# A change to a kernel

A Trainium2 kernel in raw Bass. Each change is traced through the code before it is run; then its result is given, and at the end why.

## The inputs

From the reference program:

~~~python
kernel_name = 'mk_flamingo_gated_d1_seqx_r2_4541a5'
~~~

The reference program's inputs, by name, type and shape:

~~~text
x: float32 [32, 224, 512]
ctx_768: float32 [32, 750, 384]
mask_BxS_bk0: bool [32, 224]
g_xattn: float32 [1]
g_ffn: float32 [1]
L0_xattn_Wq: float32 [512, 512]
L0_xattn_Wkv: float32 [1024, 384]
L0_ffn_w1: float32 [2048, 512]
L0_ffn_b1: float32 [2048]
L0_ffn_w2: float32 [512, 2048]
L0_ffn_b2: float32 [512]
~~~

## The kernel

This version passes the check below. Parts that the changes do not touch are left out, as marked.

~~~python
from contextlib import ExitStack
import concourse.bass as bass
from concourse import mybir
F32, F32R = mybir.dt.float32, mybir.dt.float32r
BF16, F16 = mybir.dt.bfloat16, mybir.dt.float16
I32, U8 = mybir.dt.int32, mybir.dt.uint8
ALU = mybir.AluOpType
ACT = mybir.ActivationFunctionType
AX = mybir.AxisListType
LN_EPS = 1e-5
RMS_EPS = 1e-5
CLIP = 1e-5
LEVELS = 127.0
ROUND = 12582912.0
HALF_BIAS = 1536.0
ROUND_HALF = ROUND + 0x6600
def gated_cross_attention_bit_ffn(nc, x, ctx_t, mask_row, mask_col, g_xattn, g_ffn,
                                  wq_t, wkv_t, w1_t, b1, w2_t, b2, out):
    B, S, D = x.shape
    C, M = ctx_t.shape[1], ctx_t.shape[2]
    F = w1_t.shape[1]
    H = 16
    HD = D // H
    SCALE = HD ** -0.5
    DC, CC, FC = D // 128, C // 128, F // 128
    NBLK = 4
    R = S // NBLK
    HPG = 128 // HD
    NG = H // HPG
    NP = H // 2
    PW = 2 * HD
    RP = 2 * R
    MJ = 6
    MC = M // MJ
    MH = MJ // 2
    BANK = 512
    SEGS = ((0, BANK), (BANK, M))
    QTR = 8
    NQ = B // QTR
    ROWS = B * S
    NT = ROWS // 128
    NX = 4
    FS = F // BANK
# ... lines 44 to 46 left out
    with outer:
        def sem(name):
            return outer.enter_context(nc.semaphore(name))
        def allocator(stack):
            return lambda name, shape, dt=F32: stack.enter_context(nc.sbuf_tensor(name, shape, dt))
        attn_d = nc.dram_tensor("attn_rows", [ROWS, D], F32, kind="Internal").ap()
        vmean_d = nc.dram_tensor("vmean_rows", [B, D], F32, kind="Internal").ap()
        x_flat = x.rearrange("b s d -> (b s) d")
        out_flat = out.rearrange("b s d -> (b s) d")
        psum = outer.enter_context(nc.psum_tensor("psum", [128, 8, BANK], F32))
        banks = psum[:].rearrange("p a b -> p (a b)")
        sb = allocator(outer)
# ... lines 59 to 64 left out
        sb = allocator(phase_a)
# ... lines 66 to 68 left out
        kind = sb("kind", [1, B + 1], I32)
# ... lines 70 to 72 left out
        wkv_h, wkv_l = sb("wkv_h", [128, CC, 2 * D], F32R), sb("wkv_l", [128, CC, 2 * D], F32R)
        wv = sb("wv", [128, CC, D])
        y = sb("y", [128, CC, M])
        y_h, y_l = sb("y_h", [128, CC, M], F32R), sb("y_l", [128, CC, M], F32R)
# ... lines 77 to 79 left out
        k_h, k_l = sb("k_h", [128, NG, M], F32R), sb("k_l", [128, NG, M], F32R)
# ... lines 81 to 85 left out
        x_rstd = sb("x_rstd", [R, 1])
        x_keep = sb("x_keep", [R, 1])
        xn_t = sb("xn_t", [128, DC * R])
        q_h, q_l = sb("q_h", [128, NG, HPG, R], F32R), sb("q_l", [128, NG, HPG, R], F32R)
        nmax = sb("nmax", [RP, NP])
        den = sb("den", [RP, NP])
        rden = sb("rden", [R, 2 * NP])
# ... lines 93 to 102 left out
        ps_score = [banks[:, 2 * BANK * i:2 * BANK * i + M] for i in range(2)]
        ps_v = [psum[0:MC, 4 + i, :] for i in range(2)]
# ... lines 105 to 108 left out
        ps_q = psum[:, 7, DC * R:DC * R + NG * R].rearrange("p (g n) -> p g n", g=NG)
# ... lines 110 to 116 left out
        a_yh, a_yl = sem("a_yh"), sem("a_yl")
        a_k, a_kh, a_kl = sem("a_k"), sem("a_kh"), sem("a_kl")
        a_v, a_va, a_vd = sem("a_v"), sem("a_va"), sem("a_vd")
        a_ys, a_vm, a_vme = sem("a_ys"), sem("a_vm"), sem("a_vme")
        a_vmd = sem("a_vmd")
        a_fill = [sem(f"a_fill{i}") for i in range(2)]
        own = {n: sem("own_" + n) for n in ("dve", "pool")}
        met = {n: sem("met_" + n) for n in ("PE", "Pool", "SP")}
        class Path:
            def __init__(self, slot, blocks):
                self.sems = []
                def new(name):
                    self.sems.append(sem(f"p{slot}_{name}"))
                    return self.sems[-1]
                self.slot, self.blocks = slot, blocks
                self.x, self.st = new("x"), new("st")
                self.mv, self.rstd, self.xn = new("mv"), new("rstd"), new("xn")
                self.xt, self.xe = new("xt"), new("xe")
                self.q, self.qh, self.ql = new("q"), new("qh"), new("ql")
                self.s, self.max, self.exp = new("s"), new("max"), new("exp")
                self.pt, self.pa, self.pd = new("pt"), new("pa"), new("pd")
                self.o, self.oe = new("o"), new("oe")
                self.rows, self.on = new("rows"), new("on")
                self.counts = dict(
                    sp=[(self.st, 16)] + [(self.x, 16)] * slot, pool=[(self.rstd, 1)],
                    act=[(self.xe, 1), (self.qh, HPG), (self.exp, NP), (self.pa, NP)],
                    dve=[(self.mv, 1), (self.xn, 1), (self.ql, HPG), (self.max, NP), (self.pd, NP), (self.oe, NG), (self.on, 1)],
                    pe=[(self.xt, 1), (self.q, 1), (self.s, NP), (self.pt, 2 * NP), (self.o, NG), (self.rows, 1)])
        last, rest = Path(0, 1), Path(1, NBLK - 1)
# ... lines 146 to 148 left out
        def wait(eng, s, value):
            if any(s is t for t in primed):
                value = value + 1
            if not isinstance(value, int) or value > 0:
                eng.wait_ge(s, value)
        class Chain:
            def __init__(self, eng, name):
                self.eng, self.sem, self.n = eng, own[name], 0
# ... lines 157 to 160 left out
            def end(self):
                self.eng.sem_clear(self.sem)
                self.n = 0
        def batch_kind(eng, b):
            return eng.value_load(kind[0:1, bass.ds(b, 1)])
        class Kinds:
            def __init__(self, eng):
                self.eng, self.next = eng, eng.alloc_register("next_kind_" + eng.engine.name)
                wait(eng, a_flag, 4)
                eng.load(self.next, kind[0:1, 0:1])
            def read_ahead(self, b):
                self.eng.load(self.next, kind[0:1, bass.ds(b + 1, 1)])
            def advance(self):
                self.kind = self.eng.snap(self.next)
        def skip(eng, counts, before):
            for s, n, blocks in counts:
                wait(eng, s, n * blocks * before)
                eng.sem_inc(s, n * blocks)
        def batch_paths(eng, name, b, kinds, shared, on_last, on_rest):
            def skip_rest():
                skip(eng, [(s, n, rest.blocks) for s, n in rest.counts[name]], b)
            with eng.If(kinds.kind > 0):
                on_last()
                with eng.If(kinds.kind > 1):
                    with eng.Fori(0, NBLK - 1) as k:
                        on_rest(eng.snap(b * (NBLK - 1) + k), k)
                with eng.Else():
                    skip_rest()
            with eng.Else():
                kinds.read_ahead(b)
                skip(eng, [(s, n, 1) for s, n in shared + last.counts[name]], b)
                skip_rest()
        def wait_alone(eng, *waits):
            for s, v in waits:
                wait(eng, s, v)
            eng.sem_inc(met[eng.engine.name], 1)
        def wait_both(eng, name, b):
            for p in (last, rest):
                s, n = dict(exp=(p.exp, NP), pa=(p.pa, NP), pd=(p.pd, NP), on=(p.on, 1))[name]
                wait(eng, s, n * p.blocks * b)
        def rows(t, b, k, n=1):
            return t[bass.ds(b * S + k * R, n * R), :]
        def one_row(t):
            return t.rearrange("(a n) -> a n", a=1)
        with nc.Block() as block:
            @block.sync
            def _(sp):
                def load_y(b):
                    sp.dma_start(y[:], ctx_t[bass.ds(b, 1)].rearrange("a (c p) m -> p (a c) m", p=128)).then_inc(a_y, 16)
                def load_x(p, b, k):
                    sp.dma_start(xa[:, p.slot, :], rows(x_flat, b, k)).then_inc(p.x, 16)
                def store(p, b, n, k):
                    wait(sp, p.on, n + 1)
                    sp.dma_start(rows(attn_d, b, k), attn[:, p.slot, :]).then_inc(p.st, 16)
# ... lines 215 to 229 left out
                def batch(b, more):
                    kinds.advance()
                    if more:
                        wait(sp, a_yl, CC * (b + 1))
                        load_y(b + 1)
                        wait_alone(sp, (last.x, 16 * (b + 1)))
                        wait_alone(sp, (last.xt, b + 1))
                        load_x(last, b + 1, NBLK - 1)
                    def on_last():
                        kinds.read_ahead(b)
                        store(last, b, b, NBLK - 1)
                    def on_rest(n, k):
                        wait_alone(sp, (rest.xt, n))
                        load_x(rest, b, k)
                        store(rest, b, n, k)
                    batch_paths(sp, "sp", b, kinds, [], on_last, on_rest)
                def fills(q):
                    wait(sp, a_vme, q + 1)
                    sp.dma_start(vmean_d[bass.ds(q * QTR, QTR), :], vmean[:]).then_inc(a_vmd, 16)
                    wait_alone(sp, (a_vmd, (q + 1) * 16))
                    with sp.Fori(0, QTR) as t:
                        b = sp.snap(q * QTR + t)
                        f = batch_kind(sp, b)
                        for i, (k, n) in enumerate(((NBLK - 1, 1), (0, NBLK - 1))):
                            with sp.If(f > i):
                                wait(sp, a_fill[i], 16 * b)
# ... lines 256 to 273 left out
            def _(pool):
# ... lines 275 to 283 left out
                def split_y(b):
                    for c in range(CC):
                        wait(pool, a_yh, CC * b + c + 1)
                        pool.tensor_tensor(y_l[:, c, :], y[:, c, :], y_h[:, c, :].bitcast(F32), ALU.subtract).then_inc(a_yl, 1)
                def rstd(p, n):
                    wait_alone(pool, (p.mv, n + 1))
                    ch.step(pool.tensor_scalar(x_var[:], x_mv[:, 1:2], 1.0, LN_EPS, ALU.mult, ALU.add))
                    pool.tensor_tensor(x_rstd[:], x_var[:], half[0:R, :], ALU.pow).then_inc(p.rstd, 1)
                    ch.end()
                def batch(b, more):
                    kinds.advance()
                    def next_y():
                        if more:
                            wait(pool, a_v, MJ * (b + 1))
                            split_y(b + 1)
                    def on_last():
                        kinds.read_ahead(b)
                        rstd(last, b)
                        next_y()
                    def on_rest(n, k):
                        rstd(rest, n)
                    batch_paths(pool, "pool", b, kinds, [], on_last, on_rest)
                    with pool.If(kinds.kind < 1):
                        next_y()
                wait(pool, a_const, 2)
                split_y(0)
                kinds = Kinds(pool)
# ... lines 311 to 314 left out
            def _(act):
                def split_y(b, c, at):
                    act.activation(y_h[:, c, :], y[:, c, :], ACT.Copy, accum_out=y_sum[:, c, at]).then_inc(a_yh, 1)
# ... lines 318 to 328 left out
                def turned(p, n):
                    wait(act, p.xt, n + 1)
                    act.activation(xn_t[:], ps_xt, ACT.Copy).then_inc(p.xe, 1)
                def heads(p, n):
                    wait(act, p.q, n + 1)
                    for i in range(HPG):
                        r = slice(HD * i, HD * i + HD)
                        act.activation(q_h[r, :, i, :], ps_q[r], ACT.Copy, scale=SCALE).then_inc(p.qh, 1)
                def attend(p, n, between):
                    n0 = act.snap(n * NP)
                    for i in range(NP + 2):
                        if i >= 2:
                            wait(act, p.pt, 2 * n0 + (2 * (i - 2) + 1))
                            act.activation(prob_t[:, i % 2, 0:MH, :].rearrange("p j n -> p (j n)"), ps_pt[0],
                                           ACT.Copy).then_inc(p.pa, 1)
                        if i < NP:
                            wait(act, p.max, n0 + (i + 1))
                            act.activation(prob[:, i % 3, :], ps_score[i % 2][0:RP, :], ACT.Exp,
                                           bias=nmax[:, i:i + 1], accum_out=den[:, i:i + 1]).then_inc(p.exp, 1)
                        between(i)
                def batch(b, more):
                    kinds.advance()
                    def next_y(c):
                        if more:
                            if c == 0:
                                wait(act, a_y, 16 * (b + 2))
                                wait(act, a_v, MJ * (b + 1))
                            split_y(b + 1, c, bass.ds(b + 1, 1))
                    def on_last():
                        for g in range(NG):
                            wait(act, a_k, NG * b + g + 1)
                            act.activation(k_h[:, g, :], ps_score[g % 2], ACT.Copy).then_inc(a_kh, 1)
                            if g == 2:
                                turned(last, b)
                        def evac_v(j):
                            wait(act, a_v, MJ * b + j + 1)
                            act.activation(v[:, j, :], ps_v[0], ACT.Copy).then_inc(a_va, 1)
                        evac_v(0)
                        kinds.read_ahead(b)
                        heads(last, b)
                        evac_v(2)
                        evac_v(4)
                        wait(act, last.rows, b)
                        wait(act, rest.rows, rest.blocks * b)
                        attend(last, b, lambda i: next_y(i // 2 - 1) if i in range(2, 2 + 2 * CC, 2) else None)
                    def on_rest(n, k):
                        turned(rest, n)
                        heads(rest, n)
                        wait(act, last.rows, b + 1)
                        wait(act, rest.rows, n)
                        attend(rest, n, lambda i: None)
                    batch_paths(act, "act", b, kinds, [(a_kh, NG), (a_va, MH)], on_last, on_rest)
                    if more:
                        with act.If(kinds.kind < 1):
                            for c in range(CC):
                                next_y(c)
                def mean_v(q):
                    wait(act, a_vm, q + 1)
                    wait(act, a_vmd, q * 16)
                    act.activation(vmean[:], ps_vm, ACT.Copy, scale=1.0 / M).then_inc(a_vme, 1)
                kinds = Kinds(act)
                with act.Fori(0, NQ - 1) as q:
                    with act.Fori(0, QTR) as t:
                        batch(act.snap(q * QTR + t), True)
# ... lines 393 to 398 left out
            def _(dve):
# ... lines 400 to 414 left out
                dve.scalar_tensor_tensor(out=kind[:, 0:B], in0=live_rest[:], scalar=2.0, in1=live[:, :, NBLK - 1],
                                         op0=ALU.mult, op1=ALU.max).then_inc(a_flag, 1)
                wait(dve, a_mcol, 1)
                kinds = Kinds(dve)
                wait(dve, a_zero, 2)
                def layer_norm(p, n, col):
                    x_rows = xa[:, p.slot, :]
                    ch.step(dve.bn_stats(x_stats[:], x_rows))
                    dve.bn_aggr(x_mv[:], x_stats[:]).then_inc(p.mv, 1)
                    wait(dve, p.rstd, n + 1)
                    ch.step(dve.tensor_tensor(x_keep[:], x_rstd[:], mcol[:, bass.ds(col, 1)], ALU.mult))
                    dve.tensor_scalar(x_rows, x_rows, x_mv[:, 0:1], x_keep[:], ALU.subtract, ALU.mult).then_inc(p.xn, 1)
                    ch.end()
                def heads(p, n):
                    for i in range(HPG):
                        r = slice(HD * i, HD * i + HD)
                        wait(dve, p.qh, HPG * n + i + 1)
                        dve.scalar_tensor_tensor(out=q_l[r, :, i, :], in0=ps_q[r], scalar=SCALE,
                                                 in1=q_h[r, :, i, :].bitcast(F32),
                                                 op0=ALU.mult, op1=ALU.subtract).then_inc(p.ql, 1)
                def attend(p, n, between):
                    n0 = dve.snap(n * NP)
                    for i in range(NP + 4):
                        if i < NP:
                            wait(dve, p.s, n0 + (i + 1))
                            dve.tensor_reduce(nmax[:, i:i + 1], ps_score[i % 2][0:RP, :], AX.X, ALU.max,
                                              negate=True).then_inc(p.max, 1)
                        if i >= 5 and i % 2:
                            g = (i - 5) // 2
                            wait(dve, p.o, NG * n + g + 1)
                            dve.tensor_copy(o_t[:, g, :], ps_o[:, g, :]).then_inc(p.oe, 1)
                        if 2 <= i < NP + 2:
                            wait(dve, p.pt, 2 * n0 + (2 * (i - 2) + 2))
                            dve.tensor_copy(prob_t[:, i % 2, MH:MJ, :].rearrange("p j n -> p (j n)"), ps_pt[1]).then_inc(p.pd, 1)
                        between(i)
# ... lines 450 to 454 left out
                                      rden[:].rearrange("p (e m a) -> p m e a", e=2, a=1).to_broadcast([R, NP, 2, HD]),
                                      ALU.mult).then_inc(p.on, 1)
                    ch.end()
                def batch(b):
                    kinds.advance()
                    def on_last():
                        wait(dve, last.x, 16 * (b + 1))
                        layer_norm(last, b, b * NBLK + NBLK - 1)
                        for g in range(NG):
                            wait(dve, a_kh, NG * b + g + 1)
                            dve.tensor_tensor(k_l[:, g, :], ps_score[g % 2], k_h[:, g, :].bitcast(F32), ALU.subtract).then_inc(a_kl, 1)
                        heads(last, b)
                        def evac_v(j):
                            wait(dve, a_v, MJ * b + j + 1)
                            dve.tensor_copy(v[:, j, :], ps_v[1]).then_inc(a_vd, 1)
                        kinds.read_ahead(b)
                        evac_v(1)
                        evac_v(3)
                        attend(last, b, lambda i: evac_v(MJ - 1) if i == 1 else None)
                    def on_rest(n, k):
                        wait(dve, rest.x, 16 * (n + 1))
                        layer_norm(rest, n, b * NBLK + k)
                        heads(rest, n)
                        attend(rest, n, lambda i: None)
                    batch_paths(dve, "dve", b, kinds, [(a_kl, NG), (a_vd, MH)], on_last, on_rest)
                with dve.Fori(0, NQ) as q:
                    with dve.Fori(0, QTR) as t:
                        batch(dve.snap(q * QTR + t))
                    wait(dve, a_yh, CC * QTR * (q + 1))
                    wait(dve, a_vm, q)
                    dve.tensor_copy(y_sum8[:], y_sum[:, :, bass.ds(q * QTR, QTR)]).then_inc(a_ys, 1)
            @block.tensor
            def _(pe):
                wait(pe, a_const, 2)
                wait(pe, a_wlo, 1)
                def split_product(out, h, l, rh, rl, first, last_, segs=None):
                    for n, (a, r) in enumerate(((h, rh), (h, rl), (l, rh))):
                        for s0, s1 in segs or ((None, None),):
                            mm = pe.matmul(out[:, s0:s1], a, r[:, s0:s1], start=first and n == 0, stop=last_ and n == 2)
                    return mm
                def turn(p, n):
                    wait_alone(pe, (p.xn, n + 1))
                    for c in range(DC):
                        mm = pe.transpose(ps_xt[:, R * c:R * c + R], xa[:, p.slot, 128 * c:128 * c + 128], ident[0:R, 0:R])
                    mm.then_inc(p.xt, 1)
                def query(p, n):
                    wait(pe, p.xe, n + 1)
                    for g in range(NG):
                        for c in range(DC):
                            mm = pe.matmul(ps_q[:, g, :], wq_s[:, c, 128 * g:128 * g + 128], xn_t[:, R * c:R * c + R],
                                           start=(c == 0), stop=(c == DC - 1))
                    mm.then_inc(p.q, 1)
                def attend(p, n, between):
                    n0 = pe.snap(n * NP)
                    wait(pe, p.ql, HPG * (n + 1))
                    for i in range(NP + 4):
                        if i < NP:
                            if i >= 2:
                                wait(pe, p.exp, n0 + (i - 1))
                            g, e = i // 2, 2 * (i % 2)
                            qh = q_h[:, g, e:e + 2, :].rearrange("p e r -> p (e r)")
                            ql = q_l[:, g, e:e + 2, :].rearrange("p e r -> p (e r)")
                            split_product(ps_score[i % 2][0:RP], qh, ql, k_h[:, g, :], k_l[:, g, :],
                                          True, True, SEGS).then_inc(p.s, 1)
                        between(i)
                        if i >= 4 and i % 2 == 0:
                            g = (i - 4) // 2
                            wait(pe, p.pa, n0 + (2 * g + 2))
# ... lines 523 to 525 left out
                            for j in range(MJ):
                                for h in range(HPG):
                                    w = 128 * g + HD * h
                                    mm = pe.matmul(ps_o[HD * h:HD * h + HD, g, :], v[:, j, w:w + HD],
                                                   prob_t[:, h // 2, j, R * (h % 2):R * (h % 2) + R],
                                                   start=(j == 0), stop=(j == MJ - 1))
                            mm.then_inc(p.o, 1)
                        if i >= 5 and i % 2:
                            g = (i - 5) // 2
                            wait_alone(pe, (p.oe, NG * n + g + 1))
                            mm = pe.transpose(ps_rows[:, 128 * g:128 * g + 128], o_t[:, g, :], ident[:])
# ... lines 537 to 547 left out
                        mm = pe.matmul(ps_den[:, NP * e:NP * e + NP], ident[0:RP, R * e:R * e + R], den[:],
                                       start=True, stop=True)
                    mm.then_inc(p.rows, 1)
                def batch(b):
                    kinds.advance()
                    def project_v(j):
                        if j < 2:
                            wait_both(pe, ("pa", "pd")[j], b)
                        else:
                            wait(pe, a_vd if j % 2 else a_va, MH * b + j // 2)
                        for c in range(CC):
                            m = slice(MC * j, MC * j + MC)
                            mm = split_product(ps_v[j % 2], y_h[:, c, m], y_l[:, c, m],
                                               wkv_h[:, c, D:], wkv_l[:, c, D:], c == 0, c == CC - 1)
                        mm.then_inc(a_v, 1)
                    def on_last():
                        wait(pe, a_yl, CC * (b + 1))
                        wait_both(pe, "exp", b)
                        for g in range(NG):
                            if g >= 2:
                                wait(pe, a_kl, NG * b + g - 1)
                            if g == 3:
                                wait_both(pe, "on", b)
                                turn(last, b)
                            for c in range(CC):
                                w = slice(128 * g, 128 * g + 128)
                                mm = split_product(ps_score[g % 2], wkv_h[:, c, w], wkv_l[:, c, w],
                                                   y_h[:, c, :], y_l[:, c, :], c == 0, c == CC - 1, SEGS)
                            mm.then_inc(a_k, 1)
                        wait(pe, a_wlo, 2)
                        project_v(0)
                        kinds.read_ahead(b)
                        wait(pe, a_wqs, 1)
                        query(last, b)
                        for j in range(1, MJ - 1):
                            project_v(j)
                        wait(pe, a_kl, NG * (b + 1))
                        wait(pe, a_va, MH * (b + 1))
                        def last_chunk(i):
                            if i == 1:
                                project_v(MJ - 1)
                            if i == 2:
                                wait(pe, a_vd, MH * (b + 1))
                        attend(last, b, last_chunk)
                    def on_rest(n, k):
                        wait(pe, last.on, b + 1)
                        wait(pe, rest.on, n)
                        turn(rest, n)
                        query(rest, n)
                        attend(rest, n, lambda i: None)
                    batch_paths(pe, "pe", b, kinds, [(a_k, NG), (a_v, MJ)], on_last, on_rest)
                kinds = Kinds(pe)
                with pe.Fori(0, NQ) as q:
                    with pe.Fori(0, QTR) as t:
                        batch(pe.snap(q * QTR + t))
                    wait(pe, a_ys, q + 1)
                    wait(pe, last.on, QTR * (q + 1))
                    wait(pe, rest.on, rest.blocks * QTR * (q + 1))
                    for c in range(CC):
                        mm = pe.matmul(ps_vm, y_sum8[:, c, :], wv[:, c, :], start=(c == 0), stop=(c == CC - 1))
                    mm.then_inc(a_vm, 1)
                    wait(pe, a_vme, q + 1)
        phase_b = ExitStack()
        outer.enter_context(phase_b)
        sb = allocator(phase_b)
        w1_q = sb("w1_q", [128, DC, F], BF16)
# ... lines 614 to 674 left out
                def store(k, half_):
                    wait(sp, t_yo, k + 1)
                    sp.dma_start(out_flat[bass.ds(k * 128, 128), :], yo[:, half_, :]).then_inc(b_st[half_], 16)
# ... lines 678 to 867 left out
_LAUNCH = ("x", "ctx_t", "mask_row", "mask_col", "g_xattn", "g_ffn", "wq_t", "wkv_t", "w1_t", "b1", "w2_t", "b2")
def kernel(x, ctx_768, mask_BxS_bk0, g_xattn, g_ffn, L0_xattn_Wq, L0_xattn_Wkv,
# ... lines 870 to 882 left out
    for name in _LAUNCH:
        a = np.ascontiguousarray(laid_out[name])
        arrays["in_" + name] = a
        args.append(nc.dram_tensor("in_" + name, a.shape, mybir.dt.from_np(a.dtype), kind="ExternalInput").ap())
    out = nc.dram_tensor("out_rows", x.shape, F32, kind="ExternalOutput").ap()
# ... lines 888 to 891 left out
~~~

## The check

Each version is built for the chip and then run in the instruction-level simulator with its race detector on. The run must end, and the outputs must be finite and agree with the reference within bounds. A version can fail by a data race, a semaphore race, a deadlock, NaN or inf, wrong values, a read of memory that it has not written, or a refusal by the build. The simulator fills memory that was never written with NaN and refuses most reads of bytes that still belong to an earlier tile. The race detector takes semaphore waits and drains, with what follows from them, as order. Queue order serves between TensorE's matmuls and transposes, except in the row-tile case below; on another engine it does not order a compute instruction's write after an earlier compute instruction's read, whatever the distance. It also counts as data races, when nothing orders them, two engines on one PSUM bank and 32-partition quadrant, reads included; two matmuls from different row tiles of one tiling mode into one bank and quadrant; and two Pool instructions in which different Q7 cores both read or both write the same 16 partitions, the cores being counted from each operand's start partition. A wait on an engine's compute instruction covers its earlier compute instructions. Most reads of SBUF or PSUM bytes last written under another tensor's name are refused, padding included.

## Change 1, to the kernel above

~~~diff
--- before.py
+++ after.py
@@ -86,7 +86,7 @@
         x_rstd = sb("x_rstd", [R, 1])
         x_keep = sb("x_keep", [R, 1])
         xn_t = sb("xn_t", [128, DC * R])
-        q_h, q_l = sb("q_h", [128, NG, HPG, R], F32R), sb("q_l", [128, NG, HPG, R], F32R)
+        q_h, q_l = sb("q_h", [128, 2, NG, HPG, R], F32R), sb("q_l", [128, 2, NG, HPG, R], F32R)
         nmax = sb("nmax", [RP, NP])
         den = sb("den", [RP, NP])
         rden = sb("rden", [R, 2 * NP])
@@ -121,7 +121,7 @@
         a_vmd = sem("a_vmd")
         a_fill = [sem(f"a_fill{i}") for i in range(2)]
         own = {n: sem("own_" + n) for n in ("dve", "pool")}
-        met = {n: sem("met_" + n) for n in ("PE", "Pool", "SP")}
+        met = {n: sem("met_" + n) for n in ("PE", "Pool", "SP", "Activation")}
         class Path:
             def __init__(self, slot, blocks):
                 self.sems = []
@@ -161,8 +161,6 @@
             def end(self):
                 self.eng.sem_clear(self.sem)
                 self.n = 0
-        def batch_kind(eng, b):
-            return eng.value_load(kind[0:1, bass.ds(b, 1)])
         class Kinds:
             def __init__(self, eng):
                 self.eng, self.next = eng, eng.alloc_register("next_kind_" + eng.engine.name)
@@ -172,32 +170,34 @@
                 self.eng.load(self.next, kind[0:1, bass.ds(b + 1, 1)])
             def advance(self):
                 self.kind = self.eng.snap(self.next)
-        def skip(eng, counts, before):
-            for s, n, blocks in counts:
-                wait(eng, s, n * blocks * before)
-                eng.sem_inc(s, n * blocks)
-        def batch_paths(eng, name, b, kinds, shared, on_last, on_rest):
-            def skip_rest():
-                skip(eng, [(s, n, rest.blocks) for s, n in rest.counts[name]], b)
+        def skip(eng, counts):
+            for s, n, before in counts:
+                wait(eng, s, before)
+                eng.sem_inc(s, n)
+        def batch_paths(eng, name, b, kinds, shared, first, before_rest, on_rest, after_rest, no_rest, last_block, on_none):
+            def counts(p):
+                return [(s, n * p.blocks, n * p.blocks * b) for s, n in p.counts[name]]
             with eng.If(kinds.kind > 0):
-                on_last()
+                first()
                 with eng.If(kinds.kind > 1):
+                    before_rest()
                     with eng.Fori(0, NBLK - 1) as k:
                         on_rest(eng.snap(b * (NBLK - 1) + k), k)
+                    after_rest()
                 with eng.Else():
-                    skip_rest()
+                    no_rest()
+                    skip(eng, counts(rest))
+                last_block()
             with eng.Else():
                 kinds.read_ahead(b)
-                skip(eng, [(s, n, 1) for s, n in shared + last.counts[name]], b)
-                skip_rest()
+                skip(eng, shared + counts(last) + counts(rest))
+                on_none()
+        def nothing():
+            pass
         def wait_alone(eng, *waits):
             for s, v in waits:
                 wait(eng, s, v)
             eng.sem_inc(met[eng.engine.name], 1)
-        def wait_both(eng, name, b):
-            for p in (last, rest):
-                s, n = dict(exp=(p.exp, NP), pa=(p.pa, NP), pd=(p.pd, NP), on=(p.on, 1))[name]
-                wait(eng, s, n * p.blocks * b)
         def rows(t, b, k, n=1):
             return t[bass.ds(b * S + k * R, n * R), :]
         def one_row(t):
@@ -235,21 +235,19 @@
                         wait_alone(sp, (last.x, 16 * (b + 1)))
                         wait_alone(sp, (last.xt, b + 1))
                         load_x(last, b + 1, NBLK - 1)
-                    def on_last():
-                        kinds.read_ahead(b)
-                        store(last, b, b, NBLK - 1)
                     def on_rest(n, k):
                         wait_alone(sp, (rest.xt, n))
                         load_x(rest, b, k)
                         store(rest, b, n, k)
-                    batch_paths(sp, "sp", b, kinds, [], on_last, on_rest)
+                    batch_paths(sp, "sp", b, kinds, [], lambda: kinds.read_ahead(b), nothing, on_rest, nothing, nothing,
+                                lambda: store(last, b, b, NBLK - 1), nothing)
                 def fills(q):
                     wait(sp, a_vme, q + 1)
                     sp.dma_start(vmean_d[bass.ds(q * QTR, QTR), :], vmean[:]).then_inc(a_vmd, 16)
                     wait_alone(sp, (a_vmd, (q + 1) * 16))
                     with sp.Fori(0, QTR) as t:
                         b = sp.snap(q * QTR + t)
-                        f = batch_kind(sp, b)
+                        f = sp.value_load(kind[0:1, bass.ds(b, 1)])
                         for i, (k, n) in enumerate(((NBLK - 1, 1), (0, NBLK - 1))):
                             with sp.If(f > i):
                                 wait(sp, a_fill[i], 16 * b)
@@ -296,15 +294,12 @@
                         if more:
                             wait(pool, a_v, MJ * (b + 1))
                             split_y(b + 1)
-                    def on_last():
+                    def first():
                         kinds.read_ahead(b)
                         rstd(last, b)
-                        next_y()
                     def on_rest(n, k):
                         rstd(rest, n)
-                    batch_paths(pool, "pool", b, kinds, [], on_last, on_rest)
-                    with pool.If(kinds.kind < 1):
-                        next_y()
+                    batch_paths(pool, "pool", b, kinds, [], first, nothing, on_rest, nothing, nothing, next_y, next_y)
                 wait(pool, a_const, 2)
                 split_y(0)
                 kinds = Kinds(pool)
@@ -333,10 +328,10 @@
                     wait(act, p.q, n + 1)
                     for i in range(HPG):
                         r = slice(HD * i, HD * i + HD)
-                        act.activation(q_h[r, :, i, :], ps_q[r], ACT.Copy, scale=SCALE).then_inc(p.qh, 1)
-                def attend(p, n, between):
+                        act.activation(q_h[r, p.slot, :, i, :], ps_q[r], ACT.Copy, scale=SCALE).then_inc(p.qh, 1)
+                def attend(p, n, steps, between):
                     n0 = act.snap(n * NP)
-                    for i in range(NP + 2):
+                    for i in steps:
                         if i >= 2:
                             wait(act, p.pt, 2 * n0 + (2 * (i - 2) + 1))
                             act.activation(prob_t[:, i % 2, 0:MH, :].rearrange("p j n -> p (j n)"), ps_pt[0],
@@ -346,6 +341,9 @@
                             act.activation(prob[:, i % 3, :], ps_score[i % 2][0:RP, :], ACT.Exp,
                                            bias=nmax[:, i:i + 1], accum_out=den[:, i:i + 1]).then_inc(p.exp, 1)
                         between(i)
+                def k_hi(b, g):
+                    wait(act, a_k, NG * b + g + 1)
+                    act.activation(k_h[:, g, :], ps_score[g % 2], ACT.Copy).then_inc(a_kh, 1)
                 def batch(b, more):
                     kinds.advance()
                     def next_y(c):
@@ -354,12 +352,10 @@
                                 wait(act, a_y, 16 * (b + 2))
                                 wait(act, a_v, MJ * (b + 1))
                             split_y(b + 1, c, bass.ds(b + 1, 1))
-                    def on_last():
-                        for g in range(NG):
-                            wait(act, a_k, NG * b + g + 1)
-                            act.activation(k_h[:, g, :], ps_score[g % 2], ACT.Copy).then_inc(a_kh, 1)
-                            if g == 2:
-                                turned(last, b)
+                    def first():
+                        for g in range(2, NG):
+                            k_hi(b, g)
+                        turned(last, b)
                         def evac_v(j):
                             wait(act, a_v, MJ * b + j + 1)
                             act.activation(v[:, j, :], ps_v[0], ACT.Copy).then_inc(a_va, 1)
@@ -368,24 +364,36 @@
                         heads(last, b)
                         evac_v(2)
                         evac_v(4)
-                        wait(act, last.rows, b)
-                        wait(act, rest.rows, rest.blocks * b)
-                        attend(last, b, lambda i: next_y(i // 2 - 1) if i in range(2, 2 + 2 * CC, 2) else None)
                     def on_rest(n, k):
                         turned(rest, n)
                         heads(rest, n)
-                        wait(act, last.rows, b + 1)
+                        wait(act, last.rows, b)
                         wait(act, rest.rows, n)
-                        attend(rest, n, lambda i: None)
-                    batch_paths(act, "act", b, kinds, [(a_kh, NG), (a_va, MH)], on_last, on_rest)
-                    if more:
-                        with act.If(kinds.kind < 1):
+                        attend(rest, n, range(NP + 2), lambda i: None)
+                    def last_block():
+                        def between(i):
+                            if more and i in range(2, 2 + 2 * CC, 2):
+                                next_y(i // 2 - 1)
+                            if more and i == NP + 1:
+                                k_hi(b + 1, 0)
+                        wait(act, last.rows, b)
+                        attend(last, b, range(NP + 2), between)
+                        if more:
+                            k_hi(b + 1, 1)
+                    def on_none():
+                        if more:
                             for c in range(CC):
                                 next_y(c)
+                            for g in range(2):
+                                k_hi(b + 1, g)
+                    batch_paths(act, "act", b, kinds, [(a_kh, NG - 2, NG * b + 2), (a_va, MH, MH * b)], first, nothing, on_rest,
+                                lambda: wait_alone(act, (rest.rows, rest.blocks * (b + 1))), nothing, last_block, on_none)
                 def mean_v(q):
                     wait(act, a_vm, q + 1)
                     wait(act, a_vmd, q * 16)
                     act.activation(vmean[:], ps_vm, ACT.Copy, scale=1.0 / M).then_inc(a_vme, 1)
+                for g in range(2):
+                    k_hi(0, g)
                 kinds = Kinds(act)
                 with act.Fori(0, NQ - 1) as q:
                     with act.Fori(0, QTR) as t:
@@ -415,7 +423,6 @@
                 dve.scalar_tensor_tensor(out=kind[:, 0:B], in0=live_rest[:], scalar=2.0, in1=live[:, :, NBLK - 1],
                                          op0=ALU.mult, op1=ALU.max).then_inc(a_flag, 1)
                 wait(dve, a_mcol, 1)
-                kinds = Kinds(dve)
                 wait(dve, a_zero, 2)
                 def layer_norm(p, n, col):
                     x_rows = xa[:, p.slot, :]
@@ -429,20 +436,22 @@
                     for i in range(HPG):
                         r = slice(HD * i, HD * i + HD)
                         wait(dve, p.qh, HPG * n + i + 1)
-                        dve.scalar_tensor_tensor(out=q_l[r, :, i, :], in0=ps_q[r], scalar=SCALE,
-                                                 in1=q_h[r, :, i, :].bitcast(F32),
+                        dve.scalar_tensor_tensor(out=q_l[r, p.slot, :, i, :], in0=ps_q[r], scalar=SCALE,
+                                                 in1=q_h[r, p.slot, :, i, :].bitcast(F32),
                                                  op0=ALU.mult, op1=ALU.subtract).then_inc(p.ql, 1)
+                def negated_max(p, n, i):
+                    wait(dve, p.s, n * NP + (i + 1))
+                    dve.tensor_reduce(nmax[:, i:i + 1], ps_score[i % 2][0:RP, :], AX.X, ALU.max,
+                                      negate=True).then_inc(p.max, 1)
                 def attend(p, n, between):
                     n0 = dve.snap(n * NP)
-                    for i in range(NP + 4):
-                        if i < NP:
-                            wait(dve, p.s, n0 + (i + 1))
-                            dve.tensor_reduce(nmax[:, i:i + 1], ps_score[i % 2][0:RP, :], AX.X, ALU.max,
-                                              negate=True).then_inc(p.max, 1)
+                    for i in range(2, NP + 4):
                         if i >= 5 and i % 2:
                             g = (i - 5) // 2
                             wait(dve, p.o, NG * n + g + 1)
                             dve.tensor_copy(o_t[:, g, :], ps_o[:, g, :]).then_inc(p.oe, 1)
+                        if i < NP:
+                            negated_max(p, n, i)
                         if 2 <= i < NP + 2:
                             wait(dve, p.pt, 2 * n0 + (2 * (i - 2) + 2))
                             dve.tensor_copy(prob_t[:, i % 2, MH:MJ, :].rearrange("p j n -> p (j n)"), ps_pt[1]).then_inc(p.pd, 1)
@@ -455,34 +464,62 @@
                                       rden[:].rearrange("p (e m a) -> p m e a", e=2, a=1).to_broadcast([R, NP, 2, HD]),
                                       ALU.mult).then_inc(p.on, 1)
                     ch.end()
-                def batch(b):
+                def k_lo(b, g):
+                    wait(dve, a_kh, NG * b + g + 1)
+                    dve.tensor_tensor(k_l[:, g, :], ps_score[g % 2], k_h[:, g, :].bitcast(F32), ALU.subtract).then_inc(a_kl, 1)
+                for g in range(2):
+                    k_lo(0, g)
+                kinds = Kinds(dve)
+                def batch(b, more):
                     kinds.advance()
-                    def on_last():
+                    def evac_v(j):
+                        wait(dve, a_v, MJ * b + j + 1)
+                        dve.tensor_copy(v[:, j, :], ps_v[1]).then_inc(a_vd, 1)
+                    def first():
                         wait(dve, last.x, 16 * (b + 1))
                         layer_norm(last, b, b * NBLK + NBLK - 1)
-                        for g in range(NG):
-                            wait(dve, a_kh, NG * b + g + 1)
-                            dve.tensor_tensor(k_l[:, g, :], ps_score[g % 2], k_h[:, g, :].bitcast(F32), ALU.subtract).then_inc(a_kl, 1)
+                        for g in range(2, NG):
+                            k_lo(b, g)
                         heads(last, b)
-                        def evac_v(j):
-                            wait(dve, a_v, MJ * b + j + 1)
-                            dve.tensor_copy(v[:, j, :], ps_v[1]).then_inc(a_vd, 1)
                         kinds.read_ahead(b)
                         evac_v(1)
                         evac_v(3)
-                        attend(last, b, lambda i: evac_v(MJ - 1) if i == 1 else None)
                     def on_rest(n, k):
                         wait(dve, rest.x, 16 * (n + 1))
                         layer_norm(rest, n, b * NBLK + k)
                         heads(rest, n)
+                        for i in range(2):
+                            negated_max(rest, n, i)
                         attend(rest, n, lambda i: None)
-                    batch_paths(dve, "dve", b, kinds, [(a_kl, NG), (a_vd, MH)], on_last, on_rest)
-                with dve.Fori(0, NQ) as q:
-                    with dve.Fori(0, QTR) as t:
-                        batch(dve.snap(q * QTR + t))
+                    def start_last():
+                        for i in range(2):
+                            negated_max(last, b, i)
+                    def no_rest():
+                        start_last()
+                        evac_v(MJ - 1)
+                    def last_block():
+                        attend(last, b, lambda i: k_lo(b + 1, 0) if more and i == NP + 1 else None)
+                        if more:
+                            k_lo(b + 1, 1)
+                    def on_none():
+                        if more:
+                            for g in range(2):
+                                k_lo(b + 1, g)
+                    batch_paths(dve, "dve", b, kinds, [(a_kl, NG - 2, NG * b + 2), (a_vd, MH, MH * b)], first,
+                                lambda: evac_v(MJ - 1), on_rest,
+                                start_last, no_rest, last_block, on_none)
+                def sum_y(q):
                     wait(dve, a_yh, CC * QTR * (q + 1))
                     wait(dve, a_vm, q)
                     dve.tensor_copy(y_sum8[:], y_sum[:, :, bass.ds(q * QTR, QTR)]).then_inc(a_ys, 1)
+                with dve.Fori(0, NQ - 1) as q:
+                    with dve.Fori(0, QTR) as t:
+                        batch(dve.snap(q * QTR + t), True)
+                    sum_y(q)
+                with dve.Fori((NQ - 1) * QTR, B - 1) as b:
+                    batch(b, True)
+                batch(B - 1, False)
+                sum_y(NQ - 1)
             @block.tensor
             def _(pe):
                 wait(pe, a_const, 2)
@@ -504,19 +541,19 @@
                             mm = pe.matmul(ps_q[:, g, :], wq_s[:, c, 128 * g:128 * g + 128], xn_t[:, R * c:R * c + R],
                                            start=(c == 0), stop=(c == DC - 1))
                     mm.then_inc(p.q, 1)
+                def scores(p, n0, i):
+                    if i >= 2:
+                        wait(pe, p.exp, n0 + (i - 1))
+                    g, e = i // 2, 2 * (i % 2)
+                    qh = q_h[:, p.slot, g, e:e + 2, :].rearrange("p e r -> p (e r)")
+                    ql = q_l[:, p.slot, g, e:e + 2, :].rearrange("p e r -> p (e r)")
+                    split_product(ps_score[i % 2][0:RP], qh, ql, k_h[:, g, :], k_l[:, g, :],
+                                  True, True, SEGS).then_inc(p.s, 1)
                 def attend(p, n, between):
                     n0 = pe.snap(n * NP)
-                    wait(pe, p.ql, HPG * (n + 1))
-                    for i in range(NP + 4):
+                    for i in range(2, NP + 4):
                         if i < NP:
-                            if i >= 2:
-                                wait(pe, p.exp, n0 + (i - 1))
-                            g, e = i // 2, 2 * (i % 2)
-                            qh = q_h[:, g, e:e + 2, :].rearrange("p e r -> p (e r)")
-                            ql = q_l[:, g, e:e + 2, :].rearrange("p e r -> p (e r)")
-                            split_product(ps_score[i % 2][0:RP], qh, ql, k_h[:, g, :], k_l[:, g, :],
-                                          True, True, SEGS).then_inc(p.s, 1)
-                        between(i)
+                            scores(p, n0, i)
                         if i >= 4 and i % 2 == 0:
                             g = (i - 4) // 2
                             wait(pe, p.pa, n0 + (2 * g + 2))
@@ -530,6 +567,7 @@
                                                    prob_t[:, h // 2, j, R * (h % 2):R * (h % 2) + R],
                                                    start=(j == 0), stop=(j == MJ - 1))
                             mm.then_inc(p.o, 1)
+                        between(i)
                         if i >= 5 and i % 2:
                             g = (i - 5) // 2
                             wait_alone(pe, (p.oe, NG * n + g + 1))
@@ -548,11 +586,18 @@
                         mm = pe.matmul(ps_den[:, NP * e:NP * e + NP], ident[0:RP, R * e:R * e + R], den[:],
                                        start=True, stop=True)
                     mm.then_inc(p.rows, 1)
-                def batch(b):
+                def project_k(b, g, chunks=range(CC)):
+                    for c in chunks:
+                        w = slice(128 * g, 128 * g + 128)
+                        mm = split_product(ps_score[g % 2], wkv_h[:, c, w], wkv_l[:, c, w],
+                                           y_h[:, c, :], y_l[:, c, :], c == 0, c == CC - 1, SEGS)
+                    if c == CC - 1:
+                        mm.then_inc(a_k, 1)
+                def batch(b, more):
                     kinds.advance()
                     def project_v(j):
                         if j < 2:
-                            wait_both(pe, ("pa", "pd")[j], b)
+                            wait(pe, last.pd if j else last.pa, NP * b)
                         else:
                             wait(pe, a_vd if j % 2 else a_va, MH * b + j // 2)
                         for c in range(CC):
@@ -560,20 +605,12 @@
                             mm = split_product(ps_v[j % 2], y_h[:, c, m], y_l[:, c, m],
                                                wkv_h[:, c, D:], wkv_l[:, c, D:], c == 0, c == CC - 1)
                         mm.then_inc(a_v, 1)
-                    def on_last():
-                        wait(pe, a_yl, CC * (b + 1))
-                        wait_both(pe, "exp", b)
-                        for g in range(NG):
-                            if g >= 2:
-                                wait(pe, a_kl, NG * b + g - 1)
-                            if g == 3:
-                                wait_both(pe, "on", b)
-                                turn(last, b)
-                            for c in range(CC):
-                                w = slice(128 * g, 128 * g + 128)
-                                mm = split_product(ps_score[g % 2], wkv_h[:, c, w], wkv_l[:, c, w],
-                                                   y_h[:, c, :], y_l[:, c, :], c == 0, c == CC - 1, SEGS)
-                            mm.then_inc(a_k, 1)
+                    def first():
+                        for g in range(2, NG):
+                            wait(pe, a_kl, NG * b + g - 1)
+                            project_k(b, g)
+                        wait(pe, last.on, b)
+                        turn(last, b)
                         wait(pe, a_wlo, 2)
                         project_v(0)
                         kinds.read_ahead(b)
@@ -582,31 +619,76 @@
                         for j in range(1, MJ - 1):
                             project_v(j)
                         wait(pe, a_kl, NG * (b + 1))
-                        wait(pe, a_va, MH * (b + 1))
-                        def last_chunk(i):
-                            if i == 1:
-                                project_v(MJ - 1)
-                            if i == 2:
-                                wait(pe, a_vd, MH * (b + 1))
-                        attend(last, b, last_chunk)
                     def on_rest(n, k):
-                        wait(pe, last.on, b + 1)
                         wait(pe, rest.on, n)
+                        wait(pe, last.ql, HPG * (b + 1))
                         turn(rest, n)
                         query(rest, n)
-                        attend(rest, n, lambda i: None)
-                    batch_paths(pe, "pe", b, kinds, [(a_k, NG), (a_v, MJ)], on_last, on_rest)
-                kinds = Kinds(pe)
-                with pe.Fori(0, NQ) as q:
-                    with pe.Fori(0, QTR) as t:
-                        batch(pe.snap(q * QTR + t))
+                        wait(pe, rest.ql, HPG * (n + 1))
+                        wait(pe, rest.exp, NP * n)
+                        for i in range(2):
+                            scores(rest, n * NP, i)
+                        attend(rest, n, wait_v)
+                    def wait_v(i):
+                        if i == 2:
+                            wait(pe, a_va, MH * (b + 1))
+                            wait(pe, a_vd, MH * (b + 1))
+                    def start_last():
+                        wait(pe, last.ql, HPG * (b + 1))
+                        for i in range(2):
+                            scores(last, b * NP, i)
+                    def after_rest():
+                        wait(pe, rest.exp, NP * rest.blocks * (b + 1))
+                        wait(pe, rest.pa, NP * rest.blocks * (b + 1))
+                        wait(pe, rest.pd, NP * rest.blocks * (b + 1))
+                        wait(pe, rest.on, rest.blocks * (b + 1))
+                        start_last()
+                    def no_rest():
+                        start_last()
+                        project_v(MJ - 1)
+                    def last_block():
+                        def fill(i):
+                            wait_v(i)
+                            if i == NP:
+                                wait(pe, a_yl, CC * (b + 2))
+                                wait(pe, last.exp, NP * b + NP - 1)
+                                project_k(b + 1, 0)
+                            elif i == NP + 2:
+                                wait(pe, last.exp, NP * (b + 1))
+                                project_k(b + 1, 1, (0,))
+                            elif i == NP + 3:
+                                project_k(b + 1, 1, (1,))
+                        attend(last, b, fill if more else wait_v)
+                        if more:
+                            project_k(b + 1, 1, (2,))
+                    def on_none():
+                        if more:
+                            wait(pe, a_yl, CC * (b + 2))
+                            wait(pe, a_kl, NG * b + 2)
+                            for g in range(2):
+                                project_k(b + 1, g)
+                    batch_paths(pe, "pe", b, kinds, [(a_k, NG - 2, NG * b + 2), (a_v, MJ, MJ * b)], first,
+                                lambda: project_v(MJ - 1), on_rest,
+                                after_rest, no_rest, last_block, on_none)
+                def mean_v(q):
                     wait(pe, a_ys, q + 1)
                     wait(pe, last.on, QTR * (q + 1))
-                    wait(pe, rest.on, rest.blocks * QTR * (q + 1))
                     for c in range(CC):
                         mm = pe.matmul(ps_vm, y_sum8[:, c, :], wv[:, c, :], start=(c == 0), stop=(c == CC - 1))
                     mm.then_inc(a_vm, 1)
                     wait(pe, a_vme, q + 1)
+                wait(pe, a_yl, CC)
+                for g in range(2):
+                    project_k(0, g)
+                kinds = Kinds(pe)
+                with pe.Fori(0, NQ - 1) as q:
+                    with pe.Fori(0, QTR) as t:
+                        batch(pe.snap(q * QTR + t), True)
+                    mean_v(q)
+                with pe.Fori((NQ - 1) * QTR, B - 1) as b:
+                    batch(b, True)
+                batch(B - 1, False)
+                mean_v(NQ - 1)
         phase_b = ExitStack()
         outer.enter_context(phase_b)
         sb = allocator(phase_b)
~~~

### Trace

1. Hunks in order.
- q_h and q_l gain a slot dimension of 2.
- met gains "Activation".
- batch_kind is inlined in fills, and wait_both is removed.
- skip takes absolute "before" counts, and batch_paths gets more hooks. The new order is first, rest blocks, last block.
- SP stores the last block after the rest.
- Pool calls next_y in last_block or on_none.
- ACT: k_hi for groups 0 and 1 of b+1 moves into batch b. The den waits change.
- DVE: k_lo moves the same way. negated_max is split out, o_t copies precede maxima, and the loop is peeled at B-1.
- PE: project_k for groups 0 and 1 of b+1 runs inside attend(last, b) on ps_score. project_v(5) moves before the rest blocks, and mean_v drops its rest.on wait.

2. Shapes. `e = 2 * (i % 2)` with g = i//2 fits HPG=4, HD=32, D=512, NG=4, NP=8, and M=750 fits MC=125. The chunks (0,), (1,), (2,) need CC=3. next_y runs at i=2,4,6 within 10 steps, which agrees. With c==2 in the third call, a_k is incremented once. `q_h[r, p.slot, :, i, :]` is [32, NG, R], matching ps_q[r]. q_h and q_l grow by 16·R·4 bytes each, at most 4 KiB. The visible large tiles sum to well below 208 KiB, so space is not the issue.

3. Start-up. PE waits a_yl 3, then issues K(0,0) and K(0,1), so a_k=2. ACT runs k_hi(0,0..1) before Kinds(act), and DVE runs k_lo(0,0..1) before Kinds(dve). Can DVE block the flag others need? The kind write with a_flag precedes k_lo. PE's a_const and a_wlo waits stand where they stood. Some producers lie in omitted lines. Nothing printed makes them depend on Kinds.

4. Counts, b=0, 1 and last. first(b) waits a_kl ≥ 4b+1 before K(b,2) into ps_score[0]. For b=0 that is k_lo(0,0), which itself waited on a_kh, so both readers of banks 0-1 are done. K(b,3) waits 4b+2. At the end a_kl=4b+4. Batch b's last block adds groups 0 and 1 of b+1, giving 4(b+1)+2, the value that `NG * b + 2` in skip expects for b+1. Batch B-1 has more=False on PE and DVE. ACT's calls are omitted, but its more flag existed before.

5. A batch with kind 0: PE skip waits a_k ≥ 4b+2 and adds 2, then waits a_v ≥ 6b and adds 6. ACT and DVE do likewise. Could the a_v increment release y_h too early? K(b,0..1) were the only pending readers of y_h(b), and the a_k wait completes them. on_none then needs a_yl ≥ 3(b+2). ACT gets a_v = 6(b+1), runs next_y, and Pool follows. `wait(pe, a_kl, NG * b + 2)` closes the score banks. The sequencer increments come after a wait for the full previous count, so no wait is met by mixed increments.

6. K inside the last attend. PE at i=8 waits `last.exp, NP * b + NP - 1`, that is exp of i=6, the last user of ps_score[0]. At i=10 it waits 8(b+1), exp of i=7, before ps_score[1]. Maxima precede exps, so DVE reads are covered. Does k_hi(b+1,0) overwrite K still in use? It waits a_k, whose matmul follows all eight scores on PE, and TensorE completes in order. The same holds for k_lo and k_l.

7. Deadlock in that stretch. PE i=8 needs a_yl. ACT's next_y(2) runs at i=6 and needs only pt of 4 and max of 6, both fed by PE i ≤ 6. ACT i=9 needs pt of 7, then k_hi(b+1,0), whose K was issued at PE i=8. DVE i=9 copies o_t 2, then pd of 7, then k_lo(b+1,0). PE i=9 needs oe 3, and i=10 needs pa and pd 8, both ahead of the k work in those queues. DVE i=11 needs o 4 from PE i=10. ACT's k_hi(b+1,1) waits for chunk 2 after attend. No cycle. Reordering o_t before the maxima is also safe: DVE i=5 needs o 1 from PE i=4, which needs exp 3.

8. The group in ps_score[1] is open across i=10, 11 and the end. Intervening matmuls write ps_rows and ps_den. By the Trainium skill's PSUM page a start clears bits only in its own bank and quadrants. The placement of ps_den and ps_rows is omitted. If ps_den sat in the spare columns of bank 3 this would break, and ACT would collide as well. No printed line says so, and ps_o cannot sit there, since the passing code reads it on DVE during scores.

9. V. project_v(5) goes to ps_v[1] after a_vd ≥ 3b+2, before the rest blocks or after two scores when kind is 1. DVE's evac_v(5) sits at the matching place. ps_pt reuse: wait_v(2) waits a_va and a_vd ≥ 3(b+1), and between(2) is reached before the first v read at i=4. The prob transposes are in omitted lines after it. The removed rest.pa and rest.pd waits are replaced in after_rest, and project_v(0) and (1) wait the last path, which now ends each batch.

10. Query data across the rest blocks. Last's q lives in slot 0 while the rest use slot 1. ps_q and ps_xt are shared in bank 7. turn(rest) comes after `wait(pe, last.ql, HPG * (b + 1))`, so ACT's and DVE's reads are done. The next rest waits rest.on n, and its ql was waited before its scores. xn_t is rewritten only after an xt that follows the earlier query on PE.

11. den, nmax and rden. ACT writes den in rest n after last.rows ≥ b and rest.rows ≥ n, with last(b) still ahead. last_block comes after rest.rows ≥ 3(b+1). For kind 1 the previous last.rows ≥ b follows all older rest rows. nmax: PE waits rest.exp before the next first scores, and DVE waits that s. rden on DVE is write after earlier read, which queue order does not cover. after_rest waits rest.on ≥ 3(b+1), then scores, and DVE waits last.s. That closes it. x_keep is closed by the qh wait that follows xn.

12. mean_v without rest.on: last.on ≥ 8(q+1) is a later DVE instruction and covers it. Are k_lo reads of the next batch still in flight? `wait(pe, a_ys, q + 1)` follows k_lo(b+1,1) on DVE, and so k_hi too. Whatever bank ps_vm has, it is free.

13. SP: load_y(b+1) and load_x(last, b+1) stay at batch start, and the last store follows the rest stores, as DVE now produces them. Pool's split_y(b+1) needs only a_v, met before attend(last), and rstd(last, b+1) comes later. No cycle. The name "Activation" follows the engine naming of "Pool" and "SP".

14. Weighing. No fault was found in the printed lines. The riskiest access is project_k(b+1, g) writing the score banks under the last block's softmax, closed by `wait(pe, last.exp, NP * b + NP - 1)` and `wait(pe, last.exp, NP * (b + 1))`. The remaining risk is the unseen PSUM placement and unseen users of removed helpers. The forecast is a pass.

Verdict before the run: it passes the check (chance of passing: 85 in 100).

### Result

The version passed the check.

## Why change 1 passed

A near version deadlocked:

~~~text
DeadlockException: Deadlock detected!
simulate(): machine quiescent with 42 timeline(s) still parked — deadlock:
  core 0 I-102: parked on SemWait { wait: SyncWait { sync_type: semaphore, id: 139, ant_name: Some("p0_xt"), wait_mode: sem_ge_reg, wait_value: None, wait_reg: Some("SP_tmp_99") }, receive_overhead_ns: 0 }
  core 0 I-1744: parked on SemWait { wait: SyncWait { sync_type: semaphore, id: 117, ant_name: Some("a_kh"), wait_mode: sem_ge_reg, wait_value: None, wait_reg: Some("DVE_tmp_1741") }, receive_overhead_ns: 7 }
[cut]
~~~

From that version to this one:

~~~diff
--- before.py
+++ after.py
@@ -424,5 +424,4 @@
                                          op0=ALU.mult, op1=ALU.max).then_inc(a_flag, 1)
                 wait(dve, a_mcol, 1)
-                kinds = Kinds(dve)
                 wait(dve, a_zero, 2)
                 def layer_norm(p, n, col):
@@ -469,4 +468,7 @@
                     wait(dve, a_kh, NG * b + g + 1)
                     dve.tensor_tensor(k_l[:, g, :], ps_score[g % 2], k_h[:, g, :].bitcast(F32), ALU.subtract).then_inc(a_kl, 1)
+                for g in range(2):
+                    k_lo(0, g)
+                kinds = Kinds(dve)
                 def batch(b, more):
                     kinds.advance()
~~~

The easiest place to break is the hand-over of K groups 0 and 1. `first()` now starts at group 2 on PE, ACT and DVE, so each batch relies on its predecessor for the first two groups. Batch 0 has no predecessor.

On DVE the gap is filled by `for g in range(2):` with `k_lo(0, g)` before the batch loop, which brings a_kl to 2. PE's `wait(pe, a_kl, NG * b + g - 1)` then asks for 1 before group 2 and 2 before group 3, and both are met.

The near version lacks exactly that loop. No printed DVE line before batch 0 then raises a_kl. If batch 0 is live, PE stays at a_kl ≥ 1 and never issues K(0,2). ACT therefore cannot do `k_hi(0, 2)`, and DVE's `k_lo(b, 2)` waits for a_kh ≥ 3 while a_kh stands at 2. The message shows DVE parked on a_kh. It also shows SP parked on p0_xt, likely `wait_alone(sp, (last.xt, b + 1))`, because `turn(last, b)` follows the blocked K groups. The register values and the PE entry are not printed. A skipped batch 0 would park DVE in `skip` on a_kl ≥ 2, so the wait on a_kh points to a live batch 0.

The counting rule comes from the code: each batch must begin at 4b+2, with NG = 4 inferred. The move of `kinds = Kinds(dve)` is not needed to explain the deadlock.

The trace in hindsight. The forecast was right. Steps 3 and 4 decided it: the start-up calls give a_k, a_kh and a_kl the value 2, and the last block or `on_none()` restores 4(b+1)+2 for the next batch. The near run confirms that the DVE start-up loop is essential.

One sentence of step 13 is false, without effect on the verdict. Step 13 says that Pool's split_y(b+1) needs only a_v, but `split_y` also has `wait(pool, a_yh, CC * b + c + 1)`. ACT raises a_yh in next_y at i = 2, 4 and 6 of the last attend, or in `on_none()`, so there is still no cycle.

Step 7 rests on left-out transposes that raise p.pt, step 8 on the unseen placement of ps_den and ps_rows, and step 9 on the omitted transposes. The pass settles these doubts for the simulator's check only. Behaviour on a chip was not run.

To carry over. When a software pipeline moves the first pieces of a batch into the preceding one, check on every engine that a prologue supplies them for batch 0, and that the live and skipped paths both leave the same semaphore counts.
